# A change to a kernel

A Trainium2 kernel in raw Bass. Each change is traced through the code before it is run; then its result is given, and at the end why.

## The inputs

From the reference program:

~~~python
kernel_name = 'mk_decoder_postln_d1_seqx_r4_ecc4c3'
~~~

The reference program's inputs, by name, type and shape:

~~~text
x: float32 [32, 256, 256]
ctx_1024: float32 [32, 120, 256]
fside_1xSxS2_0: float32 [1, 256, 120]
L0_attn_Wq: float32 [256, 256]
L0_attn_Wk: float32 [16, 256]
L0_attn_Wv: float32 [16, 256]
L0_xattn_W1: float32 [256, 256]
L0_xattn_b1: float32 [256]
L0_xattn_W2: float32 [256, 256]
L0_xattn_b2: float32 [256]
L0_ffn_Wg: float32 [8, 256]
L0_ffn_W1: float32 [8, 1024, 256]
L0_ffn_b1: float32 [8, 1024]
L0_ffn_Wo: float32 [256, 512]
L0_ffn_bo: float32 [256]
~~~

## The kernel

This version passes the check below. Parts that the changes do not touch are left out, as marked.

~~~python
from contextlib import ExitStack
import numpy as np
import concourse.bass as bass
from concourse import mybir
F32 = mybir.dt.float32
BF16 = mybir.dt.bfloat16
F32R = mybir.dt.float32r
U32 = mybir.dt.uint32
ALU = mybir.AluOpType
ACT = mybir.ActivationFunctionType
AX = mybir.AxisListType
P = 128
# ... lines 13 to 17 left out
class Step:
    def __init__(self, j, r):
        self.j, self.r = j, r
    def back(self, k):
        return Step(self.j, self.r - k)
    @property
    def fixed(self):
        return isinstance(self.j, int)
    @property
    def n(self):
        return 4 * self.j + self.r
    @property
    def half(self):
        return 2 * self.j + self.r // 2
    @property
    def s2(self):
        return self.r % 2
# ... lines 35 to 46 stand in the diff
    NH = 16
    DK = D // NH
    DC = D // P
    QC = S // P
    E = io["wg_t"].shape[1]
    UNITS = 16
    SELF_SCALE = DK ** -0.5
    CROSS_SCALE = D ** -0.5
    GROUP = 4 * SC
    NGROUP = B // 4
    STRIDE = dram["stride"]
    def sb(name, shape, dt=F32):
        return ctx.enter_context(nc.sbuf_tensor(name, shape, dt))
    def ps(name, shape, dt=F32):
        return ctx.enter_context(nc.psum_tensor(name, shape, dt))
    def sem(name):
        return dram["semaphores"].enter_context(nc.semaphore(name))
    base, ident, neg_half, neg_one, eps_c = (dram[k] for k in ("base", "ident", "neg_half", "neg_one", "eps_c"))
    ROW = D + E + 2
    keymap = sb("keymap", [P, DC, B * SC])
    keybias = sb("keybias", [P, B * SC])
# ... lines 68 to 78 left out
    with nc.sbuf_tensor("pad", [P, 2 * E, ROW], F32) as pad:
        pass
    sb("w1_hi_high", [P, dram["w1_piece"] * E // 2])
    qstack = sb("qstack", [P, 4, NH, S], BF16)
    with (nc.sbuf_tensor("w1", [P, DC, D], F32) as w1, nc.sbuf_tensor("w2t", [P, DC, D], F32) as w2t,
          nc.sbuf_tensor("wc", [P, DC, D], F32) as wc, nc.sbuf_tensor("gram", [P, DC, D], F32) as gram,
          nc.sbuf_tensor("ctx_t", [P, DC, 2, GROUP], F32) as ctx_t):
        pass
# ... lines 87 to 133 left out
    logits = sb("logits", [P, 2, QC, E])
    top = sb("top", [P, 2, QC, 8])
    topi = sb("topi", [P, 2, QC, 8], U32)
    topf = sb("topf", [P, 2, QC, 2])
    gneg = sb("gneg", [P, 2, QC])
    gexp = sb("gexp", [P, 2, QC, E])
    gsum = sb("gsum", [P, 2, QC])
    gtop = sb("gtop", [P, 2, QC, 2])
    gden = sb("gden", [P, 2, QC])
    hot = sb("hot", [P, 2, QC, 2, E])
    hotsum = sb("hotsum", [P, 2, QC, E], BF16)
    before = sb("before", [P, P], BF16)
    all_ones = sb("all_ones", [P, P], BF16)
    place = sb("place", [P, 2, QC, E])
# ... lines 148 to 153 stand in the diff
    psA = ps("psA", [P, 512])
    psB = ps("psB", [P, 512])
    names = [
        "projections_loaded", "setup_loaded", "ctx_group_even", "ctx_group_odd", "consts_made", "wc_product", "c_product", "wc_copied", "gram_product",
        "gram_copied", "keymap_product", "keymap_copied", "vectors_spread", "bias_copied", "mask_ready",
        "xt_loaded0", "xt_loaded1", "xres_loaded0", "xres_loaded1", "ctxv_loaded0", "ctxv_loaded1",
        "q_stored", "q_stacked0", "q_stacked1", "m_stacked0", "m_stacked1", "x2_stored0", "x2_stored1",
        "dispatched0", "dispatched1",
        "q_projected", "kv_projected", "max_scored", "m_transposed", "scored", "pv_done", "att_transposed",
        "x1_transposed", "cross_scored", "cprob_transposed", "cross_out", "x2_transposed", "gate_scored", "counted",
        "q1_cast", "kv_cast", "k_mid", "m_copied", "exp_done", "att_copied", "x1t_copied", "cross_exp",
        "cprobt_copied", "x2t_copied", "gate_exp",
        "q_rest", "k_rest", "k_split", "max_reduced", "m_split", "att_normed", "var1_ready", "x1_ready",
        "cross_masked", "y2_ready", "var2_ready", "x2_ready", "gate_max", "hot_ready", "comb_ready", "slots_ready", "slot_link", "stats1_ready",
# ... lines 168 to 171 left out
    def wait(eng, name, value):
        if isinstance(value, int) and value <= 0:
            return
        eng.wait_ge(sm[name], value)
    def done(b, per=1, k=None):
        k = per if k is None else k
        return per * b.n + k
    def active(b):
        return not b.fixed or 0 <= b.n < B
    def clamp(b):
        return Step(0, B - 1) if b.fixed and b.n >= B else b
    def pipeline(eng, step):
        for n in range(B + 7):
            step(Step(0, n))
    def load_context_group(eng, g):
        name = "ctx_group_odd" if g % 2 else "ctx_group_even"
# ... lines 188 to 193 stand in the diff
        return psS[:, g] if draining(t) else psA
    def context_group(t, u):
        places = [(0, UNITS)] * 2 + [(n, k) for n in (1, 2) for k in (3, 8, 13)]
        return [g for g in range(NGROUP) if t.fixed and (t.n, u) == places[g]]
    def sync(sp):
        for dst, src in ((wq, io["wq_t"].rearrange("(c p) o -> p c o", p=P)),
                         (wv, io["wv_t"].rearrange("(c p) o -> p c o", p=P))):
            sp.dma_start(dst[:, :, :], src).then_inc(sm["projections_loaded"], 16)
        for k in range(KROWS // DK):
            sp.dma_start(wk[:, :, k * DK:(k + 1) * DK],
                         io["wk_t"].rearrange("(c p) o -> p c o", p=P)).then_inc(sm["projections_loaded"], 16)
        def load_setup():
            for dst, src in (
                (w1, io["w1"].rearrange("(c p) o -> p c o", p=P)), (w2t, io["w2_t"].rearrange("(c p) o -> p c o", p=P)),
                (wg, io["wg_t"].rearrange("(c p) o -> p c o", p=P)), (mask, io["mask"].rearrange("(c p) k -> p c k", p=P)),
            ):
                sp.dma_start(dst[:, :, :], src).then_inc(sm["setup_loaded"], 16)
            for dst, src in ((b1c, io["b1"]), (b2c, io["b2"])):
                sp.dma_start(dst[:, :], src).then_inc(sm["setup_loaded"], 16)
            for g in range(2):
                load_context_group(sp, g)
        def load_experts(t):
# ... lines 216 to 229 stand in the diff
                sp.dma_start(dram["wo_raw"][:, :, :], io["wo_t"].rearrange("(c p) d -> p c d", p=P)
                             ).then_inc(dram["wo_loaded"], 16)
# ... lines 232 to 237 stand in the diff
                sp.dma_start(xt[:, b.s2], io["x_t"][bass.ds(b.n, 1)].rearrange("o (c p) s -> p (o c) s", p=P)
# ... lines 239 to 244 stand in the diff
            if active(b):
                wait(sp, "comb_ready", done(b))
                rows = dram["sum"].rearrange("(b s) d -> b s d", s=S)[bass.ds(b.n, 1)]
                sp.dma_start(rows.rearrange("o (c p) d -> p (o c) d", p=P), x2[:, b.s2, :, 0:D + E]
                             ).then_inc(sm[f"x2_stored{b.s2}"], 16)
            b = t.back(3)
            if active(b):
                wait(sp, "y1_ready", done(b.back(2)))
                sp.dma_start(xres[:, b.s2], io["x"][bass.ds(b.n, 1)].rearrange("o (c p) d -> p (o c) d", p=P)
                             ).then_inc(sm[f"xres_loaded{b.s2}"], 16)
            b = t.back(4)
            if active(b):
                wait(sp, "cross_out", done(b.back(2)))
                sp.dma_start(ctxv[:, b.s2], io["context"][bass.ds(b.n, 1)].rearrange("o k d -> (o k) d")
                             ).then_inc(sm[f"ctxv_loaded{b.s2}"], 16)
            if active(t):
                wait(sp, "q1_cast", done(t))
                wait(sp, "q_split", done(t, 2))
                sp.dma_start(dram["q"][t.s2].rearrange("t (c p) s -> p t c s", p=P), qpart[:, t.s2]
                             ).then_inc(sm["q_stored"], 16)
            b = t.back(2)
            if active(b):
                wait(sp, "m_copied", done(b))
                sp.dma_start(qstack[KROWS:KROWS + MROWS, b.s4], mrows[:, b.s2]).then_inc(sm[f"m_stacked{b.s2}"], 16)
            b = t
            if active(b):
                wait(sp, "q_stored", done(b, 16))
                wait(sp, "scored", done(b.back(4), UNITS))
                for i, part in enumerate(QPART):
# ... lines 274 to 279 stand in the diff
    def drained(sp):
        for s in range(2):
            sp.wait_ge(sm[f"x2_stored{s}"], 16 * (B // 2))
            sp.wait_ge(sm[f"dispatched{s}"], 2 * QC * 16 * (B // 2))
    def gpsimd(pool):
        pool.memset(ident[:, :], 0.0).then_inc(sm["pool_chain"], 1)
        pool.memset(neg_half[:, :], -0.5)
        pool.memset(neg_one[:, :], -1.0)
        pool.memset(eps_c[:, :], EPS)
        pool.memset(all_ones[:, :], 1.0)
        pool.memset(before[:, :], 1.0)
        pool.iota(base[:, 0, :], pattern=[[STRIDE, E]], base=0, channel_multiplier=0,
                  allow_small_or_imprecise_dtypes=True)
        for s in range(2):
# ... lines 294 to 307 left out
        def expert_constants():
# ... lines 309 to 318 left out
            pool.iota(pad[:, :, D + E], pattern=[[2 * P, 2 * E]], base=2 * B * S, channel_multiplier=2,
                      allow_small_or_imprecise_dtypes=True).then_inc(sm["pool_chain"], 1)
            pool.wait_ge(sm["pool_chain"], 6)
            pool.dma_start(dram["pad_rows"].rearrange("(k p) r -> p k r", p=P), pad[:, 0:E, :]
                           ).then_inc(dram["pads_stored"], 16)
            pool.dma_start(dram["lists"][E * STRIDE:E * STRIDE + E * P, :].rearrange("(k p) r -> p k r", p=P),
                           pad[:, E:, :]).then_inc(dram["pads_stored"], 16)
# ... lines 326 to 344 left out
        def step(t):
# ... lines 346 to 350 left out
            if active(t):
# ... lines 352 to 357 left out
                pool.tensor_tensor(qpart[:, t.s2, 2], qrest[:, t.s2], qpart[:, t.s2, 1], ALU.subtract
# ... lines 359 to 365 left out
            if active(b4):
                wait(pool, "att_normed", done(b4, 2))
                wait(pool, f"xres_loaded{b4.s2}", 16 * b4.half + 16)
# ... lines 369 to 371 left out
            if active(b4):
# ... lines 373 to 381 left out
                pool.tensor_tensor(mask_b[:, b4.s2], mask[:, :, :],
                                   keybias[:, bass.ds(b4.n * SC, SC)].unsqueeze(1).to_broadcast([P, QC, SC]), ALU.add
                                   ).then_inc(sm["mask_ready"], 1)
        pipeline(pool, step)
    def tensor(pe):
# ... lines 387 to 428 left out
        bank_a = {"x1_transposed": ("x1t_copied", 5, 1, 1), "cross_scored": ("score_link", 5, 1, 1),
# ... lines 430 to 434 left out
        def bank_read(bank, t, use):
            order = list(bank)
            i = order.index(use)
            for k in range(len(order)) if not 8 <= t.n < B else ((i - 1) % len(order),):
                name, lag, per, nth = bank[order[k]]
# ... lines 440 to 442 left out
                wait(pe, name, per * b.n + nth)
        def att_transpose(t, g):
            b = t.back(4)
            wait(pe, "att_copied", 2 * b.n + g + 1)
            if draining(t):
                wait(pe, "max_reduced", UNITS * B)
# ... lines 449 to 465 left out
        def keep_busy(count):
            for _ in range(count):
                mm(psS[:, 0, 0:P], all_ones[:, :], before[:, :], start=True, stop=True)
        def step(t):
            b1, b2, b3, b4, b5, b6 = (t.back(k) for k in range(1, 7))
            for u in range(UNITS):
# ... lines 472 to 483 left out
                if u == 2 and active(t):
                    wait(pe, f"xt_loaded{t.s2}", 16 * t.half + 16)
# ... lines 486 to 491 left out
                if u == 4 and active(b5):
                    wait(pe, "x1t_copied", done(b5))
                    bank_read(bank_a, t, "cross_scored")
# ... lines 495 to 498 left out
                    last.then_inc(sm["cross_scored"], 1)
# ... lines 500 to 540 left out
                if u == 14 and active(b5):
                    wait(pe, "cprobt_copied", done(b5))
                    wait(pe, f"ctxv_loaded{b5.s2}", 16 * b5.half + 16)
# ... lines 544 to 558 left out
                if active(b1):
                    if u == 0:
                        wait(pe, f"q_stacked{b1.s2}", 6 * 16 * (b1.half + 1))
# ... lines 562 to 569 left out
                if active(b3):
                    if u == 0:
                        wait(pe, f"m_stacked{b3.s2}", 16 * b3.half + 16)
                    g, kc, i = u // 8, u // 4 % 2, u % 4
                    wait(pe, "exp_done", UNITS * b3.n + u - 1)
                    heads = qstack[0:KROWS + MROWS, b3.s4, 8 * g + i:8 * g + i + 5:4, :]
                    mm(psT[:, u % 2, :], kstack[0:KROWS + MROWS, b3.s4, kc * P:(kc + 1) * P], heads,
                       start=True, stop=True).then_inc(sm["scored"], 1)
                    if u % 4 == 1 and u > 4:
                        pv(b3, u // 4 - 1)
            if t.fixed and t.n == 0:
                fold_projections()
            for g in context_group(t, UNITS):
                map_contexts(g)
            if t.fixed and t.n == 2:
                wait(pe, "keymap_copied", 2 * NGROUP)
            if t.n == B + 5:
                keep_busy(80)
        pipeline(pe, step)
# ... lines 589 to 604 stand in the diff
                last = copy(wc[:, oc, :], psO[:, oc, 0:D])
            last.then_inc(sm["wc_copied"], 1)
            act.wait_ge(sm["gram_product"], 1)
            for ic in range(DC):
                last = copy(gram[:, ic, :], psO[:, ic, 0:D])
            last.then_inc(sm["gram_copied"], 1)
            act.wait_ge(sm["gram_copied"], 2)
        def copy_keymap(g):
            act.wait_ge(sm["keymap_product"], g + 1)
            for ic in range(DC):
                nc.scalar.activation(keymap[:, ic, g * GROUP:(g + 1) * GROUP], psO[:, ic, 0:GROUP], ACT.Identity,
                                     bias=uvec[:, ic:ic + 1]).then_inc(sm["keymap_copied"], 1)
            if g + 2 < NGROUP:
                load_context_group(act, g + 2)
        def norm(x, rs, shift, y, b, ready, name):
# ... lines 620 to 624 left out
        def copy_att(b, g):
            wait(act, "pv_done", 4 * b.n + 2 * g + 2)
            wait(act, "att_transposed", 2 * b.n + g - 1)
            copy(att_t[:, g, :], psO[:, g, :]).then_inc(sm["att_copied"], 1)
        def step(t):
            b2, b3, b4, b5, b6 = (t.back(k) for k in range(2, 7))
            for u in range(UNITS):
# ... lines 632 to 639 left out
                if u == 2 and active(b5) and not draining(t):
                    wait(act, "x1_transposed", done(b5))
                    wait(act, "cross_scored", done(b5.back(2)))
                    copy(x1t[:, b5.s2].rearrange("p c s -> p (c s)"), psA[:, :]).then_inc(sm["x1t_copied"], 1)
                if u == 3 and active(t):
                    wait(act, "q_projected", done(t))
                    wait(act, "q_stored", done(t.back(2), 16))
                    copy(qpart[:, t.s2, 0].rearrange("p c s -> p (c s)"), psB[:, :]).then_inc(sm["q1_cast"], 1)
                if u == 4 and active(b6) and not draining(t):
                    wait(act, f"x2_stored{b6.s2}", 16 * b6.half)
                    wait(act, "x2_transposed", done(b6.back(2)))
                    wait(act, f"dispatched{b6.s2}", 2 * QC * 16 * b6.half)
                    norm(x2, rstd2, shift2, y2, b6, "rstd2_ready", "x2_ready")
                if u == 6 and active(b6) and not draining(t):
                    wait(act, "x2_transposed", done(b6))
                    wait(act, "gate_scored", done(b6.back(2)))
                    copy(x2t[:, b6.s2].rearrange("p c s -> p (c s)"), psB[:, :]).then_inc(sm["x2t_copied"], 1)
                if u == 7 and active(b2):
                    wait(act, "m_transposed", done(b2))
                    wait(act, f"m_stacked{b2.s2}", 16 * b2.half)
                    copy(mrows[:, b2.s2], psA[0:MROWS * NH * QC, 0:P // 2].bitcast(BF16)).then_inc(sm["m_copied"], 1)
# ... lines 661 to 669 left out
                if u == 10 and active(b5):
                    wait(act, "cprob_transposed", done(b5))
                    wait(act, "cross_out", done(b5.back(2)))
                    copy(cprob_t[:, b5.s2], psB[0:SC, 0:S]).then_inc(sm["cprobt_copied"], 1)
# ... lines 674 to 682 left out
                if u == 12 and active(t):
                    wait(act, "kv_projected", done(t))
                    wait(act, "pv_done", 4 * (t.n - 3))
                    wait(act, "scored", UNITS * (t.n - 3))
                    copy(vaug[:, t.s4, :, 0:DK], psB[:, S:S + QC * DK].rearrange("p (c d) -> p c d", c=QC))
                    copy(kstack[0:KROWS, t.s4], psB[0:KROWS, 0:S]).then_inc(sm["kv_cast"], 1)
                if u == 13 and active(t):
                    wait(act, "k_rest", done(t))
                    copy(kstack[32:64, t.s4], krest[32:64, t.s2])
                    copy(ksmall[64:80, t.s2], krest[64:80, t.s2]).then_inc(sm["k_mid"], 1)
                if active(b3):
                    wait(act, "scored", UNITS * b3.n + u + 1)
                    if u % 4 == 0:
                        wait(act, "pv_done", 4 * b3.n + u // 4 - 1)
                    nc.scalar.activation(probs[:, u % PT, :], psT[:, u % 2, :], ACT.Exp, scale=SELF_SCALE
# ... lines 698 to 705 stand in the diff
                copy_keymap(g)
# ... lines 707 to 714 stand in the diff
            dve.wait_ge(sm["setup_loaded"], 16 * 6)
            dve.wait_ge(sm["c_product"], 1)
            v.tensor_tensor(cvec[:, :], psT[:, 0, 0:DC], b2c[:, :], ALU.add).then_inc(sm["wc_copied"], 1)
            dve.wait_ge(sm["wc_copied"], 2)
            v.tensor_copy(cvec_all[:, :, :], cvec[:, :].unsqueeze(2).to_broadcast([P, DC, P])
                          ).then_inc(sm["vectors_spread"], 1)
            dve.wait_ge(sm["gram_product"], 1)
            v.tensor_copy(uvec[:, :], psT[:, 1, 0:DC])
            v.tensor_copy(c_dot_c[:, :], psA[:, 0:1]).then_inc(sm["gram_copied"], 1)
            dve.wait_ge(sm["gram_copied"], 2)
            v.tensor_copy(uvec_all[:, :, :], uvec[:, :].unsqueeze(2).to_broadcast([P, DC, P])
                          ).then_inc(sm["vectors_spread"], 1)
        def copy_keybias(g):
            dve.wait_ge(sm["keymap_product"], g + 1)
# ... lines 729 to 752 left out
        def split_max(b, k):
            m, r, part = negmax[:, b.s2], mrest[:, b.s2], mpart[:, b.s2]
            if k == 0:
                wait(dve, "max_reduced", UNITS * (b.n + 1))
                wait(dve, "m_transposed", done(b.back(2)))
                v.tensor_copy(part[:, 0], m).then_inc(sm["m_link"], 1)
                return
            wait(dve, "m_link", 3 * b.n + k)
            if k == 1:
                v.tensor_tensor(r, m, part[:, 0], ALU.subtract).then_inc(sm["m_link"], 1)
            elif k == 2:
                v.tensor_copy(part[:, 1], r).then_inc(sm["m_link"], 1)
            else:
                v.tensor_tensor(part[:, 2], r, part[:, 1], ALU.subtract).then_inc(sm["m_split"], 1)
# ... lines 767 to 780 left out
        def drain_slot(t, u):
# ... lines 782 to 787 left out
            if active(b6):
                if u in (2, 3):
                    own_rstd(b6, mv2, vare2, rstd2, shift2, "var2_ready", "rstd2_ready", u - 2)
                if u == 3:
                    wait(dve, f"x2_stored{b6.s2}", 16 * b6.half)
                    wait(dve, "x2_transposed", done(b6.back(2)))
                    wait(dve, f"dispatched{b6.s2}", 2 * QC * 16 * b6.half)
                    own_norm(x2, rstd2, shift2, y2, b6, "rstd2_ready", "x2_ready")
            if active(b5) and u == 2:
                wait(dve, "x1_transposed", done(b5))
                wait(dve, "cross_scored", done(b5.back(2)))
# ... lines 799 to 803 left out
            if active(b4):
                if u == 4:
                    att_reciprocal(b4, 1)
                if u == 5:
                    att_norm(b4, 1)
                if u == 8:
                    wait(dve, "y1_ready", done(b4))
                    stats(y1, stats1, b4, "stats1_ready")
                if u == 9:
                    wait(dve, "stats1_ready", done(b4))
                    moments(stats1, mv1, b4, "var1_ready")
                if u in (10, 11):
                    own_rstd(b4, mv1, vare1, rstd1, shift1, "var1_ready", "rstd1_ready", u - 10)
                if u == 11:
                    wait(dve, "y2_ready", done(b4.back(2)))
# ... lines 819 to 825 stand in the diff
                for g in context_group(t, u):
                    copy_keybias(g)
                if u == 1 and active(b6):
                    wait(dve, "stats2_ready", done(b6))
                if u == 9 and active(b6):
                    wait(dve, "gate_max", done(b6))
                if u == 13 and active(b4) and not draining(t):
                    wait(dve, "stats1_ready", done(b4))
                if active(b1):
                    wait(dve, "max_scored", UNITS * b1.n + u + 1)
                    c, hp = u // 8, u % 8
                    v.tensor_reduce(negmax[:, b1.s2, 2 * hp:2 * hp + 2, c],
                                    psS[:, u % 2, :].rearrange("p (h k) -> p h k", h=2), AX.X, ALU.max, negate=True
                                    ).then_inc(sm["max_reduced"], 1)
# ... lines 840 to 860 left out
                if u == 3 and active(t):
                    wait(dve, "q1_cast", done(t))
                    wait(dve, "q_split", done(t.back(2), 2))
                    v.tensor_tensor(qrest[:, t.s2].rearrange("p c s -> p (c s)"), psB[:, :],
                                    qpart[:, t.s2, 0].rearrange("p c s -> p (c s)"), ALU.subtract
                                    ).then_inc(sm["q_rest"], 1)
                if u == 4 and active(b5):
                    wait(dve, "cross_scored", done(b5))
                    wait(dve, "cross_exp", done(b5.back(2)))
                    wait(dve, "mask_ready", done(b5))
# ... lines 871 to 912 left out
                if u == 12 and active(t):
                    wait(dve, "kv_cast", done(t))
                    wait(dve, "k_split", done(t.back(2)))
                    v.tensor_tensor(krest[0:KROWS, t.s2], psB[0:KROWS, 0:S], kstack[0:KROWS, t.s4], ALU.subtract
# ... lines 917 to 930 left out
                if u == 14 and active(t):
                    wait(dve, "k_mid", done(t))
                    v.tensor_tensor(kstack[64:80, t.s4], krest[64:80, t.s2], ksmall[64:80, t.s2], ALU.subtract
                                    ).then_inc(sm["k_split"], 1)
                if u == 13 and active(b5):
                    wait(dve, "cross_exp", done(b5))
                    v.reciprocal(crec[:, b5.s2], csum[:, b5.s2]).then_inc(sm["crec_ready"], 1)
                if u == 14 and active(b6):
                    gate(6)
                    v.reciprocal(gden[:, b6.s2], gden[:, b6.s2]).then_inc(sm["gate_link"], 1)
                if u == 14 and active(b5):
                    wait(dve, "crec_ready", done(b5))
                    wait(dve, "cross_out", done(b5))
                    for c in range(QC):
# ... lines 945 to 953 stand in the diff
                copy_keybias(g)
            if active(b6):
                gate(7)
                wait(dve, "hot_ready", done(b6))
                for c in range(QC):
                    v.scalar_tensor_tensor(x2[:, b6.s2, c, D:D + E], gexp[:, b6.s2, c, :],
                                                  gden[:, b6.s2, c:c + 1], hotsum[:, b6.s2, c, :], ALU.mult, ALU.mult)
                v.tensor_copy(x2[:, b6.s2, :, D + E + 1], topf[:, b6.s2, :, 0]).then_inc(sm["comb_ready"], 1)
                if not b6.fixed or b6.n >= 2:
                    v.tensor_scalar(x2[:, b6.s2, :, D + E], x2[:, b6.s2, :, D + E], float(4 * S), None, ALU.add)
                wait(dve, "counted", done(b6))
                wait(dve, "slot_link", 3 * b6.n - 2)
                count = psB[:, 0:3 * E].rearrange("p (c e) -> p c e", e=E)
                now, then = base[:, b6.s2, :], base[:, 1 - b6.s2, :]
# ... lines 968 to 974 stand in the diff
    number, listbase, upper = dram["number"], dram["listbase"], dram["upper"]
    T = dram["sum"].shape[0]
    D = io["x"].shape[2]
    E, _, H2 = io["f1_t"].shape
    H = H2 // 2
    DC, HC = D // P, H // P
    ROW = dram["lists"].shape[1]
    ID, FIRST = D + E, D + E + 1
    STRIDE = dram["stride"]
    TILES = 2 * T // P + E - 1
    QC = 2
    PAIRS = T // (QC * P)
    def sb(name, shape, dt=F32):
        return ctx.enter_context(nc.sbuf_tensor(name, shape, dt))
    def ps(name, shape, dt=F32):
        return ctx.enter_context(nc.psum_tensor(name, shape, dt))
    I32 = mybir.dt.int32
    rows, row_sum, x2in, y, result = (dram[k] for k in ("rows", "row_sum", "x2in", "y", "result"))
    w1_hi, w1_lo, b1, bo = dram["w1_hi"], dram["w1_lo"], dram["b1"], dram["bo"]
    wo_hi = sb("wo_hi", [P, HC, D], F32R)
    wo_lo = sb("wo_lo", [P, HC, D], F32R)
    with nc.sbuf_tensor("wo_raw", [P, HC, D], F32) as wo_raw:
# ... lines 997 to 1004 left out
    with (nc.sbuf_tensor("gt_hi", [P, 2, HC * P], F32R) as gt_hi, nc.sbuf_tensor("gt_lo", [P, 2, HC * P], F32R) as gt_lo):
        pass
# ... lines 1007 to 1042 left out
    sm = {n: dram["semaphores"].enter_context(nc.semaphore(n)) for n in names}
    def wait(eng, name, value):
        if isinstance(value, int) and value <= 0:
            return
        eng.wait_ge(sm[name], value)
# ... lines 1048 to 1053 left out
    def pipeline(eng, step):
        for r in range(8):
            step(Step(0, r))
        with eng.Fori(2, TILES // 4) as j:
# ... lines 1058 to 1061 left out
    def pair_pipeline(eng, step):
        for r in range(8):
            step(Step(0, r))
        with eng.Fori(2, PAIRS // 4) as j:
# ... lines 1066 to 1072 left out
    def copy_pads(eng, lists):
        eng.wait_ge(dram["pads_stored"], 32)
        eng.wait_ge(sm["pads_placed"], 1)
        for e in lists:
            row = eng.value_load(pad_tab[0:1, e:e + 1], min_val=0, max_val=(E - 1) * STRIDE + T)
            eng.dma_start(dram["lists"][bass.ds(row, P), :], dram["pad_rows"][e * P:(e + 1) * P, :]
# ... lines 1079 to 1109 left out
    def gpsimd(pool):
        def step(t):
            o = t.back(2)
            if active(t):
                wait(pool, f"xe_loaded{t.s4}", ring(t) + 16)
                wait(pool, "g_ready", done(o))
                pool.tensor_tensor(away[:, t.s4:t.s4 + 1], xe[:, t.s4, FIRST:FIRST + 1],
                                   expf[:, bass.ds(t.n, 1)], ALU.subtract).then_inc(sm["away_ready"], 1)
# ... lines 1118 to 1129 left out
                    pool.tensor_tensor(row_sum[:, t.s2 * QC + c], rows[:, t.s4, c, 0:H], rows[:, t.s4, c, H:2 * H], ALU.add
                                       ).then_inc(sm["rows_added"], 1)
            b = t.back(3)
            if active(b, PAIRS):
                wait(pool, "var3_ready", done(b))
                wait(pool, "normed", done(b.back(4)))
                pool.tensor_tensor(vare[:, b.s4], mv[:, b.s4, :, 1], eps_c[:, :], ALU.add)
                pool.tensor_tensor(nmean[:, b.s4], mv[:, b.s4, :, 0], neg_one[:, :], ALU.mult
                                   ).then_inc(sm["rstd3_ready"], 1)
                wait(pool, "rstd3_ready", 3 * b.n + 1)
                pool.tensor_tensor(rstd[:, b.s4], vare[:, b.s4], neg_half[:, :], ALU.pow).then_inc(sm["rstd3_ready"], 1)
                wait(pool, "rstd3_ready", 3 * b.n + 2)
                pool.tensor_tensor(shift[:, b.s4], nmean[:, b.s4], rstd[:, b.s4], ALU.mult
                                   ).then_inc(sm["rstd3_ready"], 1)
        pair_pipeline(pool, pair_step)
# ... lines 1145 to 1151 stand in the diff
                mm(out, hi[:, part], w_hi(k), start=k == 0, stop=False)
                mm(out, hi[:, part], w_lo(k), start=False, stop=False)
            lo_ready()
            for k in range(chunks):
                last = mm(out, lo[:, k * P:(k + 1) * P], w_hi(k), start=False, stop=k == chunks - 1)
            return last
        def expert(w, e, first):
            return lambda k: w[:, bass.ds(e * (DC * H2) + (k * H2 + first), H)]
        def load_expert(i):
            return pe.value_load(exp_tab[0:1, bass.ds(i.n, 1)], min_val=0, max_val=E - 1)
        ahead = []
        def step(t):
            i = t.back(1)
            if active(i):
# ... lines 1166 to 1173 left out
            if active(i):
                wait(pe, "xet_rounded", done(i))
                wait(pe, "hb_ready", done(i.back(2)))
                product(psHb[:, i.s2, :], xet_hi[:, i.s2], xet_lo[:, i.s2], expert(w1_hi, e, H), expert(w1_lo, e, H), DC,
                        lambda: wait(pe, "xet_split", done(i))).then_inc(sm["b_product"], 1)
                wait(pe, "ha_ready", done(i.back(2)))
                product(psHa[:, i.s2, :], xet_hi[:, i.s2], xet_lo[:, i.s2], expert(w1_hi, e, 0), expert(w1_lo, e, 0), DC,
# ... lines 1181 to 1184 left out
        def combine(m, s, c):
            if isinstance(m, int) and m == 0:
                pe.wait_ge(dram["wo_split"], 1)
# ... lines 1188 to 1206 left out
    def scalar(act):
        copy = nc.scalar.copy
        copy_pads(act, range(E // 2, E))
        act.wait_ge(dram["wo_loaded"], 16)
        copy(wo_hi[:, :, :], wo_raw[:, :, :]).then_inc(dram["wo_rounded"], 1)
        def step(t):
            if active(t):
                wait(act, "x_transposed", done(t))
                wait(act, "a_product", done(t.back(2)))
                copy(xet_hi[:, t.s2], psX[:, t.s2, 0:D]).then_inc(sm["xet_rounded"], 1)
# ... lines 1217 to 1222 left out
        def pair_step(t):
            for c in range(QC):
                if active(t, PAIRS):
                    wait(act, "g_transposed", QC * t.n + c + 1)
                    wait(act, "y_product", QC * t.n + c - 1)
                    copy(gt_hi[:, c], psG[:, c]).then_inc(sm["gt_rounded"], 1)
            b = t.back(3)
            if active(b, PAIRS):
                wait(act, "rstd3_ready", 3 * b.n + 3)
                wait(act, f"result_stored{b.s4}", ring(b))
                for c in range(QC):
                    last = nc.scalar.activation(result[:, b.s4, c, :], y[:, b.s4, c, :], ACT.Identity,
                                                scale=rstd[:, b.s4, c:c + 1], bias=shift[:, b.s4, c:c + 1])
                last.then_inc(sm["normed"], 1)
                wait(act, "normed", done(b))
                act.dma_start(out[bass.ds(b.n, 1)].rearrange("o p c d -> (o p) c d"), result[:, b.s4]
                              ).then_inc(sm[f"result_stored{b.s4}"], 16)
# ... lines 1240 to 1246 stand in the diff
            nonlocal links
            links += 1
            ins.then_inc(sm["table_link"], 1)
            dve.wait_ge(sm["table_link"], links)
        last = base[:, 0, :]
        v.tensor_copy(pad_tab[:, :], last).then_inc(sm["pads_placed"], 1)
        link(v.tensor_tensor(cnt[:, :], last, listbase[:, :], ALU.subtract))
        link(v.tensor_scalar(cnti[:, :], cnt[:, :], float(P - 1), None, ALU.add))
        link(v.tensor_single_scalar(cnti[:, :], cnti[:, :], 7, ALU.logical_shift_right))
        link(v.tensor_copy(ntile[:, :], cnti[:, :]))
        link(v.tensor_tensor(below[:, :, :], upper[:, :, :], ntile[:, :].unsqueeze(1).to_broadcast([P, E, E]), ALU.mult))
        v.tensor_scalar(skip[:, :], ntile[:, :], -float(P), float(STRIDE), ALU.mult, ALU.add)
        link(v.tensor_reduce(upto[:, :], below[:, :, :], AX.X, ALU.add))
        link(v.tensor_tensor(past[:, :, :], number[:, :].unsqueeze(2).to_broadcast([P, TILES, E]),
                             upto[:, :].unsqueeze(1).to_broadcast([P, TILES, E]), ALU.is_ge))
        link(v.tensor_tensor(past_skip[:, :, :], past[:, :, :], skip[:, :].unsqueeze(1).to_broadcast([P, TILES, E]),
                             ALU.mult))
        link(v.tensor_reduce(rowf[:, :], past_skip[:, :, :], AX.X, ALU.add))
        link(v.scalar_tensor_tensor(rowf[:, :], number[:, :], float(P), rowf[:, :], ALU.mult, ALU.add))
# ... lines 1266 to 1278 stand in the diff
            x, i = t, t.back(1)
            if active(x):
                wait(dve, "xet_rounded", done(x))
                v.tensor_tensor(xet_lo[:, x.s2], psX[:, x.s2, 0:D], xet_hi[:, x.s2].bitcast(F32), ALU.subtract
                                ).then_inc(sm["xet_split"], 1)
            if active(i):
                e = dve.value_load(exp_tab[0:1, bass.ds(i.n, 1)], min_val=0, max_val=E - 1)
                wait(dve, "b_product", done(i))
                wait(dve, "sig_ready", done(i.back(2)))
                v.tensor_tensor(hb[:, i.s2], psHb[:, i.s2, :], b1[:, bass.ds(e * H2 + H, H)], ALU.add
                                ).then_inc(sm["hb_ready"], 1)
                wait(dve, "away_ready", done(i))
                wait(dve, f"g_stored{i.s4}", ring(i))
                v.scalar_tensor_tensor(slot[:, i.s4:i.s4 + 1], away[:, i.s4:i.s4 + 1], 0.0, xe[:, i.s4, ID:ID + 1],
                                       ALU.not_equal, ALU.add)
                wait(dve, "a_product", done(i))
                v.tensor_tensor(g[:, i.s4], psHa[:, i.s2, :], b1[:, bass.ds(e * H2, H)], ALU.add
# ... lines 1296 to 1301 left out
        def split_rows(t, c):
            wait(dve, "gt_rounded", QC * t.n + c + 1)
            v.tensor_tensor(gt_lo[:, c], psG[:, c], gt_hi[:, c].bitcast(F32), ALU.subtract
# ... lines 1305 to 1337 left out
                split_rows(t, 1)
                finish(t, 0)
        pair_pipeline(dve, pair_step)
    return {"sync": sync, "gpsimd": gpsimd, "tensor": tensor, "scalar": scalar, "vector": vector}
def decoder_layer(nc, io, out):
    B, S, D = io["x"].shape
    E = io["wg_t"].shape[1]
    H2 = io["f1_b"].shape[1]
    T = B * S
    stride = T + P
    with ExitStack() as ctx:
        dram = {
            "q": nc.dram_tensor("q_parts", (2, 3, D, S), BF16, kind="Internal").ap(),
            "sum": nc.dram_tensor("sums", (T, D + E), F32, kind="Internal").ap(),
# ... lines 1352 to 1357 stand in the diff
            "w1_piece": D // P * H2,
            "piece": lambda e: slice(e * (D // P) * H2, (e + 1) * (D // P) * H2),
        }
        DC, H, QC, W1 = D // P, H2 // 2, 2, E * (D // P) * H2
# ... lines 1362 to 1370 stand in the diff
            place("b1", [P, E * H2])
            place("bo", [P, D])
# ... lines 1373 to 1380 stand in the diff
            place("w1_lo", [P, W1], F32R)
            second = experts(nc, late, io, dram)
        with ExitStack() as early:
            first = attention(nc, early, io, dram)
        block = ctx.enter_context(nc.Block())
        @block.sync
        def _(sp):
            first["sync"](sp)
            second["sync"](sp, first["drained"])
        @block.gpsimd
        def _(pool):
            first["gpsimd"](pool)
            second["gpsimd"](pool)
        @block.tensor
        def _(pe):
            first["tensor"](pe)
            second["tensor"](pe)
        @block.scalar
        def _(act):
            first["scalar"](act)
# ... lines 1401 to 1408 stand in the diff
    a = {k: np.asarray(v) for k, v in inputs.items()}
    D = a["x"].shape[2]
    laid = {
        "x": a["x"],
        "x_t": a["x"].transpose(0, 2, 1),
        "context": a["ctx_1024"],
        "context_t": a["ctx_1024"].reshape(-1, D).T,
        "mask": a["fside_1xSxS2_0"][0],
        "wq_t": a["L0_attn_Wq"].T,
        "wk_t": a["L0_attn_Wk"].T,
        "wv_t": a["L0_attn_Wv"].T,
        "w1": a["L0_xattn_W1"],
        "w2_t": a["L0_xattn_W2"].T,
        "b1": a["L0_xattn_b1"].reshape(-1, P).T,
        "b2": a["L0_xattn_b2"].reshape(-1, P).T,
        "wg_t": a["L0_ffn_Wg"].T,
        "f1_t": a["L0_ffn_W1"].transpose(0, 2, 1),
# ... lines 1426 to 1430 left out
    arrays, io = {}, {}
    for name, array in laid.items():
        array = np.ascontiguousarray(array)
        arrays[f"in_{name}"] = array
        io[name] = nc.dram_tensor(f"in_{name}", array.shape, mybir.dt.from_np(array.dtype), kind="ExternalInput").ap()
    out = nc.dram_tensor("out", a["x"].shape, F32, kind="ExternalOutput").ap()
    decoder_layer(nc, io, out)
    result = run_bass_kernel_spmd(nc, [arrays], core_ids=[0])
    return result.results[0]["out"]
~~~

## The check

Each version is built for the chip and then run in the instruction-level simulator with its race detector on. The run must end, and the outputs must be finite and agree with the reference within bounds. A version can fail by a data race, a semaphore race, a deadlock, NaN or inf, wrong values, a read of memory that it has not written, or a refusal by the build. The simulator fills memory that was never written with NaN and refuses most reads of bytes that still belong to an earlier tile.

## Change 1, to the kernel above

~~~diff
--- before.py
+++ after.py
@@ -35,12 +35,6 @@
     @property
     def s4(self):
         return self.r % 4
-W1_ORDER = (4, 5, 6, 7, 0, 1, 2, 3)
-def split_w1(ops, eng, dram, nth):
-    part = dram["piece"](W1_ORDER[nth])
-    eng.wait_ge(dram["w1_rounded"], nth + 1)
-    ops.tensor_tensor(dram["w1_lo"][:, part], dram["w1_raw"][:, part], dram["w1_hi"][:, part].bitcast(F32), ALU.subtract
-                      ).then_inc(dram["w1_split"], 1)
 def attention(nc, ctx, io, dram):
     B, S, D = io["x"].shape
     SC = io["context"].shape[1]
@@ -148,6 +142,10 @@
     chosen = sb("chosen", [P, 2, QC, 2, E])
     slotf = sb("slotf", [P, 2, QC, 2])
     slots = sb("slots", [P, 2, QC * 2], U32)
+    PART = 512
+    with nc.sbuf_tensor("part_raw", [P, 2, PART], F32) as part_raw:
+        pass
+    part_lo = sb("part_lo", [P, 2, PART], F32R)
     psS = ps("psS", [P, 2, 512])
     psT = ps("psT", [P, 2, 512])
     psO = ps("psO", [P, 2, 512])
@@ -188,6 +186,15 @@
         eng.dma_start(ctx_t[:, :, g % 2, :],
                       io["context_t"][:, g * GROUP:(g + 1) * GROUP].rearrange("(c p) k -> p c k", p=P)
                       ).then_inc(sm[name], 16)
+    def weight_parts(n):
+        if n in (1, 2):
+            return range(2 * n - 2, 2 * n)
+        if 3 <= n < 15:
+            return range(n + 1, n + 2)
+        return range(n, n + 1) if 16 <= n < 32 else range(0)
+    def high_half(k):
+        first = dram["w1_piece"] * E // 2 + k % 16 * PART
+        return dram["w1_hi"][:, first:first + PART]
     def draining(t):
         return t.n > B
     def att_bank(t, g):
@@ -216,14 +223,18 @@
             if t.n == B + 3:
                 wait(sp, "pv_done", 4 * B)
                 wait(sp, "exp_done", UNITS * B)
-                for e in W1_ORDER:
-                    sp.dma_start(dram["w1_raw"][:, dram["piece"](e)].rearrange("p (c h) -> p c h", c=DC),
-                                 io["f1_t"][e].rearrange("(c p) h -> p c h", p=P)
-                                 ).then_inc(dram["w1_loaded"][e], 16)
+                sp.wait_ge(dram["lo_stored"], 16 * 32)
+                for e in range(E):
+                    sp.dma_start(dram["w1_lo"][:, dram["piece"](e)].bitcast(F32), dram["w1_lo_parts"][:, dram["piece"](e)]
+                                 ).then_inc(dram["w1_loaded"], 16)
             if t.n == B + 4:
                 H2 = dram["b1"].shape[1] // E
                 wait(sp, "cross_scored", B)
                 wait(sp, "mask_ready", B)
+                sp.wait_ge(dram["hi_stored"], 16)
+                for e in range(E // 2):
+                    sp.dma_start(dram["w1_hi"][:, dram["piece"](e)].bitcast(F32), dram["w1_hi_parts"][:, dram["piece"](e)]
+                                 ).then_inc(dram["w1_loaded"], 16)
                 sp.dma_start(dram["bo"][:, :], io["bo"].unsqueeze(0).to_broadcast([P, D])
                              ).then_inc(dram["biases_loaded"], 16)
                 wait(sp, "score_link", B)
@@ -232,6 +243,22 @@
                 for e in range(E):
                     sp.dma_start(dram["b1"][:, e * H2:(e + 1) * H2], io["f1_b"][e].unsqueeze(0).to_broadcast([P, H2])
                                  ).then_inc(dram["biases_loaded"], 16)
+        def load_parts(t):
+            for k in weight_parts(t.n):
+                if k >= 2:
+                    sp.wait_ge(dram["lo_stored"], 16 * (k - 1))
+                e, c, h = k // 4, k // 2 % 2, k % 2
+                sp.dma_start(part_raw[:, k % 2], io["f1_t"][e, c * P:(c + 1) * P, h * PART:(h + 1) * PART]
+                             ).then_inc(dram["part_loaded"], 16)
+        def store_parts(t):
+            for k in weight_parts(t.n):
+                sp.wait_ge(dram["part_split"], k + 1)
+                sp.dma_start(dram["w1_lo_parts"][:, k * PART:(k + 1) * PART], part_lo[:, k % 2].bitcast(F32)
+                             ).then_inc(dram["lo_stored"], 16)
+            if t.n == 15:
+                sp.wait_ge(dram["part_rounded"], 16)
+                half = dram["w1_piece"] * E // 2
+                sp.dma_start(dram["w1_hi_parts"], dram["w1_hi"][:, half:2 * half].bitcast(F32)).then_inc(dram["hi_stored"], 16)
         def load_xt(b):
             if active(b):
                 wait(sp, "kv_projected", done(b.back(2)))
@@ -239,6 +266,7 @@
                              ).then_inc(sm[f"xt_loaded{b.s2}"], 16)
         def step(t):
             load_xt(t)
+            load_parts(t)
             if t.fixed and t.n == 0:
                 load_setup()
             b = t.back(7)
@@ -274,6 +302,7 @@
                     sp.dma_start(qstack[i * DK:(i + 1) * DK, b.s4],
                                  dram["q"][b.s2, part].rearrange("(h d) s -> d h s", d=DK)
                                  ).then_inc(sm[f"q_stacked{b.s2}"], 16)
+            store_parts(t)
             if t.fixed:
                 load_experts(t)
         pipeline(sp, step)
@@ -589,16 +618,13 @@
     def scalar(act):
         copy = nc.scalar.copy
         act.wait_ge(sm["consts_made"], 1)
-        def round_w1(e):
-            act.wait_ge(dram["w1_loaded"][e], 16)
-            if e == 4:
+        def round_part(k):
+            act.wait_ge(dram["part_loaded"], 16 * (k + 1))
+            if k == 0:
                 act.wait_ge(dram["pads_stored"], 32)
-            if e == 0:
-                wait(act, "cross_scored", B)
-                wait(act, "mask_ready", B)
-            copy(dram["w1_hi"][:, dram["piece"](e)], dram["w1_raw"][:, dram["piece"](e)]
-                 ).then_inc(dram["w1_rounded"], 1)
-        rounds = {(B + 3, 15): W1_ORDER[0:3], (B + 4, 7): W1_ORDER[3:5], (B + 4, 12): W1_ORDER[5:8]}
+            if k == 16:
+                act.wait_ge(dram["hi_stored"], 16)
+            copy(high_half(k), part_raw[:, k % 2]).then_inc(dram["part_rounded"], 1)
         def copy_projections():
             act.wait_ge(sm["wc_product"], 1)
             for oc in range(DC):
@@ -698,8 +724,9 @@
                                          ).then_inc(sm["exp_done"], 1)
                     if u == 11:
                         copy_att(b3, 0)
-                for e in rounds.get((t.n, u), ()):
-                    round_w1(e)
+                if u == 9:
+                    for k in weight_parts(t.n):
+                        round_part(k)
             if t.fixed and t.n == 0:
                 copy_projections()
             for g in context_group(t, UNITS):
@@ -707,8 +734,6 @@
         pipeline(act, step)
     def vector(dve):
         v = nc.vector
-        splits = {(B + 4, 3): 3, (B + 4, 6): 1, (B + 5, 3): 2}
-        halved = 0
         v.memset(kstack[KROWS:KROWS + MROWS], 1.0)
         dve.wait_ge(sm["consts_made"], 1)
         def copy_vectors():
@@ -819,7 +844,6 @@
                     wait(dve, "x1_transposed", done(b4.back(2)))
                     own_norm(x1, rstd1, shift1, y1, b4, "rstd1_ready", "x1_ready")
         def step(t):
-            nonlocal halved
             b1, b2, b4, b5, b6, b7 = (t.back(k) for k in (1, 2, 4, 5, 6, 7))
             gate = lambda k: dve.wait_ge(sm["gate_link"], done(b6, 7, k))
             for u in range(UNITS):
@@ -945,9 +969,11 @@
                         last = v.scalar_tensor_tensor(y2[:, b5.s2, c, :], psA[:, c * D:(c + 1) * D],
                                                       crec[:, b5.s2, c:c + 1], x1[:, b5.s2, c, :], ALU.mult, ALU.add)
                     last.then_inc(sm["y2_ready"], 1)
-                for _ in range(splits.get((t.n, u), 0)):
-                    split_w1(v, dve, dram, halved)
-                    halved += 1
+                if u == 10:
+                    for k in weight_parts(t.n):
+                        dve.wait_ge(dram["part_rounded"], k + 1)
+                        v.tensor_tensor(part_lo[:, k % 2], part_raw[:, k % 2], high_half(k).bitcast(F32), ALU.subtract
+                                        ).then_inc(dram["part_split"], 1)
             if t.fixed and t.n == 0:
                 copy_vectors()
             for g in context_group(t, UNITS):
@@ -968,7 +994,6 @@
                 v.tensor_tensor(place[:, b6.s2], count[:, 0:QC, :], now.unsqueeze(1).to_broadcast([P, QC, E]), ALU.add)
                 v.tensor_tensor(then, count[:, QC, :], now, ALU.add).then_inc(sm["slot_link"], 1)
         pipeline(dve, step)
-        return halved
     return {"sync": sync, "drained": drained, "gpsimd": gpsimd, "tensor": tensor, "scalar": scalar, "vector": vector}
 def experts(nc, ctx, io, dram):
     base, ident, neg_half, neg_one, eps_c = (dram[k] for k in ("base", "ident", "neg_half", "neg_one", "eps_c"))
@@ -1145,7 +1170,7 @@
     def tensor(pe):
         mm = nc.tensor.matmul
         pe.wait_ge(sm["tables_ready"], 2)
-        pe.wait_ge(dram["w1_split"], E)
+        pe.wait_ge(dram["w1_loaded"], 16 * (E + E // 2))
         def product(out, hi, lo, w_hi, w_lo, chunks, lo_ready):
             for k in range(chunks):
                 part = slice(k * P, (k + 1) * P)
@@ -1240,7 +1265,7 @@
         pair_pipeline(act, pair_step)
         for s in range(4):
             act.wait_ge(sm[f"result_stored{s}"], 16 * (PAIRS // 4))
-    def vector(dve, halved):
+    def vector(dve):
         v = nc.vector
         links = 0
         def link(ins):
@@ -1266,13 +1291,10 @@
         v.tensor_scalar(row_tab[:, :], rowf[:, :], float(E * STRIDE + (E - 1) * P), None, ALU.min).then_inc(sm["tables_ready"], 1)
         link(v.tensor_reduce(expf[:, :], past[:, :, :], AX.X, ALU.add))
         v.tensor_scalar(exp_tab[:, :], expf[:, :], float(E - 1), None, ALU.min).then_inc(sm["tables_ready"], 1)
-        for nth in range(halved, E):
-            split_w1(v, dve, dram, nth)
         dve.wait_ge(dram["wo_rounded"], 1)
         v.tensor_tensor(wo_lo[:, :, :], wo_raw[:, :, :], wo_hi[:, :, :].bitcast(F32), ALU.subtract
                         ).then_inc(dram["wo_split"], 1)
         dve.wait_ge(sm["tables_ready"], 2)
-        dve.wait_ge(dram["w1_split"], E)
         dve.wait_ge(dram["wo_split"], 1)
         dve.wait_ge(dram["biases_loaded"], 16 * (1 + E))
         def step(t):
@@ -1352,6 +1374,8 @@
             "g_rows": nc.dram_tensor("g_rows", (2 * (T + 2 * E * P), H2 // 2), F32, kind="Internal").ap(),
             "lists": nc.dram_tensor("lists", (E * (stride + P), D + E + 2), F32, kind="Internal").ap(),
             "pad_rows": nc.dram_tensor("pad_rows", (E * P, D + E + 2), F32, kind="Internal").ap(),
+            "w1_lo_parts": nc.dram_tensor("w1_lo_parts", (P, E * (D // P) * H2), F32, kind="Internal").ap(),
+            "w1_hi_parts": nc.dram_tensor("w1_hi_parts", (P, E // 2 * (D // P) * H2), F32, kind="Internal").ap(),
             "stride": stride,
             "out": out,
             "semaphores": ctx,
@@ -1362,9 +1386,9 @@
         for name, shape in (("base", [P, 2, E]), ("ident", [P, P]), ("neg_half", [P, QC]), ("neg_one", [P, QC]),
                             ("eps_c", [P, QC]), ("number", [P, 2 * T // P + E - 1]), ("listbase", [P, E]), ("upper", [P, E, E])):
             dram[name] = ctx.enter_context(nc.sbuf_tensor(name, shape, F32))
-        for name in ("biases_loaded", "w1_rounded", "w1_split", "wo_loaded", "wo_rounded", "wo_split", "pads_stored"):
+        for name in ("biases_loaded", "part_loaded", "part_rounded", "part_split", "lo_stored", "hi_stored",
+                     "w1_loaded", "wo_loaded", "wo_rounded", "wo_split", "pads_stored"):
             dram[name] = ctx.enter_context(nc.semaphore(name))
-        dram["w1_loaded"] = [ctx.enter_context(nc.semaphore(f"w1_loaded{e}")) for e in range(E)]
         with ExitStack() as late:
             def place(name, shape, dt=F32):
                 dram[name] = late.enter_context(nc.sbuf_tensor(name, shape, dt))
@@ -1373,8 +1397,6 @@
             with nc.sbuf_tensor("result", [P, 4, QC, D], F32) as result:
                 dram["result"] = result
             place("w1_hi", [P, W1], F32R)
-            with nc.sbuf_tensor("w1_raw", [P, W1], F32) as w1_raw:
-                dram["w1_raw"] = w1_raw
             with (nc.sbuf_tensor("rows", [P, 4, QC, 2 * H], F32) as rows, nc.sbuf_tensor("row_sum", [P, 4, H], F32) as row_sum,
                   nc.sbuf_tensor("x2in", [P, 4, QC, D + E], F32) as x2in, nc.sbuf_tensor("y", [P, 4, QC, D], F32) as y):
                 dram.update(rows=rows, row_sum=row_sum, x2in=x2in, y=y)
@@ -1401,8 +1423,8 @@
             second["scalar"](act)
         @block.vector
         def _(dve):
-            halved = first["vector"](dve)
-            second["vector"](dve, halved)
+            first["vector"](dve)
+            second["vector"](dve)
 def kernel(**inputs):
     from concourse import bacc
     from concourse.bass_utils import run_bass_kernel_spmd
~~~

### Trace

1. The diff, hunk by hunk.
- `W1_ORDER` and `split_w1` go.
- `part_raw` [P,2,512] F32 (opened and closed) and `part_lo` [P,2,512] F32R arrive in SBUF.
- `weight_parts(n)` and `high_half(k)` give part numbers and slices of `w1_hi`.
- `load_experts` now loads `w1_lo` and the lower `w1_hi` from DRAM, on one semaphore `w1_loaded`.
- `load_parts` and `store_parts` on SP use `part_loaded`, `lo_stored`, `hi_stored`, `part_split` and `part_rounded`; each is called once per step.
- ACT: `round_part` at u == 9 replaces `rounds`.
- DVE: the subtraction at u == 10 replaces `splits`, and `halved` disappears.
- PE waits `w1_loaded` for 16 * (E + E // 2); DVE in the expert phase loses its `w1_split` wait.
- Two DRAM tensors, a new semaphore list, and `w1_raw` is dropped.

2. Part numbers. n = 1 gives 0,1; n = 2 gives 2,3; n = 3..14 gives k = 4..15; n = 15 gives none; n = 16..31 gives 16..31. That is 32 parts, each once and in ascending order. `context_group` lists 2 + 6 = 8 places for `NGROUP = B // 4`, which fits B = 32, and `pipeline` runs `range(B + 7)`, so step 31 is reached. `t.n` is a Python integer in every step, because `Step(0, n)` is used.

3. Layout. With `e, c, h = k // 4, k // 2 % 2, k % 2` and PART = 512, four parts make one piece if DC = 2 and H2 = 1024. Offset e*2048 + c*1024 + h*512 equals k*512, which is the column `store_parts` writes. For `w1_hi`, k = 0..15 go to the upper half, are saved to `w1_hi_parts` at n = 15, and k = 16..31 then overwrite the upper half with experts 4..7, their final place. The lower half is loaded for e in range(4). The mapping is consistent.

4. Does `part_lo` share bytes with `part_raw`? `with nc.sbuf_tensor("part_raw", ...) as part_raw: pass` releases 4096 bytes per partition, and the next line allocates 4096 bytes. The file uses the same pattern for `pad` under `w1_hi_high`, so the two coincide. The DVE subtraction is then in place at the same element, slot by slot: output address equals input address, and neither half disturbs the other. The second operand lies elsewhere. However, this makes the load of part k depend on the store of part k-2, not only on its split.

5. Rounding overwrite. Could ACT overwrite `high_half(16)` before the saved copy is out? `if k == 16: act.wait_ge(dram["hi_stored"], 16)` closes it, and the store itself follows `part_rounded` >= 16. For k = 0, the `pad` bytes are freed by `pads_stored` >= 32, the total of its two DMAs.

6. Part loads, first trip. SP at n = 1 runs `for k in weight_parts(t.n)` with k = 0, then k = 1. `if k >= 2` is false for both, so two DMAs are issued back to back:
 - k = 0 into `part_raw[:, 0]`, then `part_loaded` += 16;
 - k = 1 into `part_raw[:, 1]`, then `part_loaded` += 16.
ACT at u = 9 executes `act.wait_ge(dram["part_loaded"], 16 * (k + 1))`: for k = 0 it waits for 16. Is any order enforced between the two loads? No wait stands between them on SP, and neither depends on the other. The Trainium skill's DMA page says completion is not FIFO per issuing engine, and that two DMAs in flight on one semaphore can meet a wait meant for the first: engine completions of k = 1 fill the count. So 16 can be reached with k = 0 only partly landed, and ACT copies `part_raw[:, 0]` early.

7. Could something else on ACT order it? Earlier waits at step 1 (`xt` through PE, `q_projected`) follow other DMAs with other semaphores; none depends on `part_loaded`. ACT's later wait for 32 covers k = 1 only. The suspicion stands: one wait value, increments from two unordered DMAs.

8. Second trip, n = 2. Load k = 2 waits `lo_stored` >= 16 and k = 3 waits >= 32, then both run in flight: total part_loaded 32 before, ACT waits 48 for k = 2 while k = 3 also adds to it. The same ambiguity appears unless load 2 happens to land before store 1, which nothing requires.

9. The `lo_stored` counts. At the end of step 1, store 0 is issued after `part_split` >= 1 and store 1 after >= 2; SP waits for neither to land. At step 2, `sp.wait_ge(dram["lo_stored"], 16 * (k - 1))` asks for 16 with two stores in flight, so store 1 can help fill it. Because of step 4, load 2 then writes bytes that store 0 may still be reading. Next trip, n = 3: k = 4 waits 48 (stores 0..2), while stores 2 and 3 were both issued at the end of step 2; again one store more can supply the count. So this wait is ambiguous on both of these trips.

10. The removed arrangement had `w1_loaded` as a list with one semaphore per expert, each waited for 16, so it had one producer per count. The waits by parity on `xt_loaded0/1` and `ctx_group_even/odd` also keep one transfer per count. The new `w1_loaded` waits for the full 192 from 12 DMAs, and `lo_stored` >= 512 at B + 3 is the full total; both of those are sound.

11. Does SP now deadlock? `store_parts` at step 1 waits `part_split` 1 and 2, needing ACT u = 9 and DVE u = 10 of step 1. Their printed inputs from SP (xt, q stores, q stack) are issued before `store_parts`, in the same step or an earlier one. `load_xt` of step 2 is delayed, but ACT and DVE do not need it at step 1. ACT's `pads_stored` wait rests on Pool lines left out; Pool's pad DMAs depend on `pool_chain`. At n = 16, the `hi_stored` store was issued in step 15. No cycle is visible.

12. Late loads. `w1_lo` is loaded at B + 3 after `pv_done` and `exp_done`, in the place where `w1_raw` was loaded under those waits; the lower `w1_hi` is loaded at B + 4 after `cross_scored` and `mask_ready`, the guard ACT's old e == 0 branch had. Both are read by PE only after `w1_loaded` >= 192. The SBUF sides are bitcast to F32, so no casting DMA arises on the SP queue. Whether the builder accepts F32R matmul operands that a DMA delivered is something the Trainium skill does not say.

13. Space. `w1_raw` was a released overlay, and the live growth is 4 KiB per partition; the full total cannot be formed from the printed lines.

14. Weighing. The first and surest fault is the shared `part_loaded` semaphore at n = 1: ACT's wait for 16 can be met by either of two unordered loads, whatever the schedule. The `lo_stored` waits at steps 2 and 3 repeat it. Values could still come out right if the simulator lands DMAs in order, but the race detector should report the wait. A memory race report is the second reading, a build refusal over F32R a distant third. The forecast is a semaphore race.

Verdict before the run: it fails with a semaphore race (chance of passing: 12 in 100).

### Result

The version failed with a semaphore race.

~~~text
SemaphoreRace: Activation (I-10451) waits for semaphore $101 part_loaded >= 16, which can be met by SP (I-80) (incremented it to 16) and also by SP (I-81) (incremented it to 32): on hardware the wait may pass after either.
~~~

## Trying a fix

Step 6 found it: Activation I-10451 is the wait for part 0, and SP I-80 and I-81 are the loads of parts 0 and 1, taking `part_loaded` to 16 and 32. Step 9's `lo_stored` repeats the slip. Each slot needs its own pair of semaphores.

~~~diff
--- before.py
+++ after.py
@@ -224,5 +224,6 @@
                 wait(sp, "pv_done", 4 * B)
                 wait(sp, "exp_done", UNITS * B)
-                sp.wait_ge(dram["lo_stored"], 16 * 32)
+                for s in range(2):
+                    sp.wait_ge(dram[f"lo_stored{s}"], 16 * 16)
                 for e in range(E):
                     sp.dma_start(dram["w1_lo"][:, dram["piece"](e)].bitcast(F32), dram["w1_lo_parts"][:, dram["piece"](e)]
@@ -247,13 +248,13 @@
             for k in weight_parts(t.n):
                 if k >= 2:
-                    sp.wait_ge(dram["lo_stored"], 16 * (k - 1))
+                    sp.wait_ge(dram[f"lo_stored{k % 2}"], 16 * (k // 2))
                 e, c, h = k // 4, k // 2 % 2, k % 2
                 sp.dma_start(part_raw[:, k % 2], io["f1_t"][e, c * P:(c + 1) * P, h * PART:(h + 1) * PART]
-                             ).then_inc(dram["part_loaded"], 16)
+                             ).then_inc(dram[f"part_loaded{k % 2}"], 16)
         def store_parts(t):
             for k in weight_parts(t.n):
                 sp.wait_ge(dram["part_split"], k + 1)
                 sp.dma_start(dram["w1_lo_parts"][:, k * PART:(k + 1) * PART], part_lo[:, k % 2].bitcast(F32)
-                             ).then_inc(dram["lo_stored"], 16)
+                             ).then_inc(dram[f"lo_stored{k % 2}"], 16)
             if t.n == 15:
                 sp.wait_ge(dram["part_rounded"], 16)
@@ -620,5 +621,5 @@
         act.wait_ge(sm["consts_made"], 1)
         def round_part(k):
-            act.wait_ge(dram["part_loaded"], 16 * (k + 1))
+            act.wait_ge(dram[f"part_loaded{k % 2}"], 16 * (k // 2 + 1))
             if k == 0:
                 act.wait_ge(dram["pads_stored"], 32)
@@ -1387,5 +1388,5 @@
                             ("eps_c", [P, QC]), ("number", [P, 2 * T // P + E - 1]), ("listbase", [P, E]), ("upper", [P, E, E])):
             dram[name] = ctx.enter_context(nc.sbuf_tensor(name, shape, F32))
-        for name in ("biases_loaded", "part_loaded", "part_rounded", "part_split", "lo_stored", "hi_stored",
+        for name in ("biases_loaded", "part_loaded0", "part_loaded1", "part_rounded", "part_split", "lo_stored0", "lo_stored1", "hi_stored",
                      "w1_loaded", "wo_loaded", "wo_rounded", "wo_split", "pads_stored"):
             dram[name] = ctx.enter_context(nc.semaphore(name))
~~~

Load k waits for all k // 2 earlier stores of its slot, and each store follows the split and the rounding, so no later increment can meet an earlier wait. Each parity has 16 stores, hence 256 at the end. Two semaphores are added, still fewer than before the change. The remaining risk is a fault in left-out lines or in the late weight loads that the first message hid. Chance of passing: 85 in 100.

The patched version passed the check.

The run confirms that the patched version passes; it was not run on a chip. The patch cures the fault: the two loads of step 1 and of step 2 may still be in flight together, and so may the two stores of each of these steps, each counted on its own slot's semaphore. It takes back no part of the change. No run tested the `lo_stored` hunks alone, so the ambiguous wait that they close rests on the code and not on a message.

## Why change 1 failed

The Trainium skill's DMA page decides it: completion is not FIFO per issuing engine, and engine completions of a second DMA can fill a count meant for the first. Before the change each expert's load had its own entry in `w1_loaded`. On a chip. The same page records stale partitions measured on trn2 with two DMAs sharing one semaphore; this kernel itself was not run on one.

The trace in hindsight. The forecast was right, on the right cause, and step 6 decided it.

Step 7 is wrong in "ACT's later wait for 32 covers k = 1 only": at n = 1 two loads give 2 * 16 = 32, so 32 requires both. It does not help, because it comes after the copy of part 0.

Step 9's second fault recounts correctly: k = 2 waits for 16 with stores 0 and 1 outstanding, and k = 4 waits for 48 after four stores were issued. The message does not name it, and the patched version lacks it through `lo_stored{k % 2}`. The overwrite that step 9 draws from it needs more: step 4's shared bytes, and a read by store 0 and a write by load 2 of the same bytes on different rings. Within one queue of one DMA engine a later packet's write comes after an earlier packet's read; across engines nothing is ordered.

Step 4's shared bytes rest on a reading of the allocator, and step 3's sizes on an "if". Step 11 leaned on left-out Pool lines. The pass settles the build doubt of step 12 over F32R operands.

To carry over. When a change streams DMAs through two slots, compare at every intermediate wait the increments that it counts with those that can arrive. An increment that it does not count races with it if that increment is ordered neither after the wait nor after the increments that the wait counts. One semaphore per slot, with reuse ordered behind the slot's previous transfer, removes the ambiguity.
